# Reordering of the stage-one software pipeline: the per-step issue order on the Activation, Vector and Tensor queues

A Trainium2 kernel in raw Bass, reviewed for correctness before it was run.

## The reference

~~~python
import numpy as np
import jax
import jax.numpy as jnp
def _softmax(x, axis=-1):
    return jax.nn.softmax(x, axis=axis)
def _gelu(x):
    return jax.nn.gelu(x, approximate=True)
def _silu(x):
    return jax.nn.silu(x)
def _sigmoid(x):
    return jax.nn.sigmoid(x)
def _layernorm(x, axis=-1, eps=1e-05):
    m = jnp.mean(x, axis=axis, keepdims=True)
    v = jnp.var(x, axis=axis, keepdims=True)
    return (x - m) / jnp.sqrt(v + eps)
def _scatter_add(tgt, idx, src, axis=0):
    return tgt.at[idx].add(src)
def _segment_sum(src, seg, n):
    return jax.ops.segment_sum(src, seg, n)
kernel_name = 'mk_seq_preln_d1_jaxref_r4_c6da50'
def setup_inputs(seed: int=0):
    np.random.seed(seed)
    _w = jnp.asarray
    def _L0_attn_setup():
        import jax, jax.numpy as jnp
        import numpy as np
        B, T, D = (4, 1024, 256)
        HD = 64
        H = D // HD
        C = 64
        key = jax.random.key(seed)
        k1, k2, k3 = jax.random.split(key, 3)
        out = jax.random.normal(k1, (B, T, D), jnp.float32)
        W_write = jax.random.normal(k2, (D, D), jnp.float32) * 0.03
        W_read = jax.random.normal(k3, (D, D), jnp.float32) * 0.03
        decay = jnp.full((H,), 4.6, jnp.float32)
        log_alpha = jnp.log(jnp.full((H,), 0.03, jnp.float32))
        return {'out': out, 'W_write': W_write, 'W_read': W_read, 'decay': decay, 'log_alpha': log_alpha}
    _L0_attn_in = _L0_attn_setup()
    def _L0_ffn_setup():
        import jax, jax.numpy as jnp
        import numpy as np
        NUM_EXPERTS = 8
        TOP_K = 2
        key = jax.random.key(seed)
        ks = jax.random.split(key, 6)
        B, S, D, F = (2, 512, 256, 1024)
        E = NUM_EXPERTS
        sd = 1.0 / np.sqrt(D)
        sf = 1.0 / np.sqrt(F)
        return {'x': jax.random.normal(ks[0], (B, S, D), dtype=jnp.float32), 'gate_w': jax.random.normal(ks[1], (E, D), dtype=jnp.float32) * sd, 'w1': jax.random.uniform(ks[2], (F, E, D), dtype=jnp.float32, minval=-sd, maxval=sd), 'b1': jax.random.uniform(ks[3], (E, F), dtype=jnp.float32, minval=-sd, maxval=sd), 'w2': jax.random.uniform(ks[4], (D, E, F), dtype=jnp.float32, minval=-sf, maxval=sf), 'b2': jax.random.uniform(ks[5], (E, D), dtype=jnp.float32, minval=-sf, maxval=sf)}
    _L0_ffn_in = _L0_ffn_setup()
    _d = {'L0_attn_out': _L0_attn_in['out'], 'L0_attn_W_write': _L0_attn_in['W_write'], 'L0_attn_W_read': _L0_attn_in['W_read'], 'L0_attn_decay': _L0_attn_in['decay'], 'L0_attn_log_alpha': _L0_attn_in['log_alpha'], 'L0_ffn_gate_w': _L0_ffn_in['gate_w'], 'L0_ffn_w1': _L0_ffn_in['w1'], 'L0_ffn_b1': _L0_ffn_in['b1'], 'L0_ffn_w2': _L0_ffn_in['w2'], 'L0_ffn_b2': _L0_ffn_in['b2']}
    _x0 = _d['L0_attn_out']
    _d['L0_attn_out'] = jax.random.normal(jax.random.fold_in(jax.random.key(seed), 1), (2, 2048, 256), dtype=_x0.dtype)
    del _x0
    return _d
def reference(L0_attn_out, L0_attn_W_write, L0_attn_W_read, L0_attn_decay, L0_attn_log_alpha, L0_ffn_gate_w, L0_ffn_w1, L0_ffn_b1, L0_ffn_w2, L0_ffn_b2):
    def _L0_attn_ref(out, W_write, W_read, decay, log_alpha):
        import jax, jax.numpy as jnp
        import numpy as np
        B, T, D = (4, 1024, 256)
        HD = 64
        H = D // HD
        C = 64
        Bb, Tt, Dd = out.shape
        d, Hh, Cc = (HD, D // HD, C)
        out32 = out.astype(jnp.float32)
        gamma = jax.nn.sigmoid(decay)
        log_gamma = jnp.log(gamma)
        v = (out32 @ W_write.T).reshape(Bb, Tt, Hh, d).transpose(0, 2, 1, 3)
        rk = out32.reshape(Bb, Tt, Hh, d).transpose(0, 2, 1, 3)
        wk = jnp.pad(rk[:, :, :-1], ((0, 0), (0, 0), (1, 0), (0, 0)))
        BH = Bb * Hh
        gamma_bh = jnp.tile(gamma, Bb)
        log_gamma_bh = jnp.tile(log_gamma, Bb)
        nC = Tt // Cc
        v_ch = v.reshape(BH, nC, Cc, d).transpose(1, 0, 2, 3)
        rk_ch = rk.reshape(BH, nC, Cc, d).transpose(1, 0, 2, 3)
        wk_ch = wk.reshape(BH, nC, Cc, d).transpose(1, 0, 2, 3)
        p = jnp.arange(Cc)
        diffs = jnp.clip(p[:, None] - 1 - p[None, :], 0)
        causal = p[:, None] > p[None, :]
        M = jnp.exp(diffs[None].astype(jnp.float32) * log_gamma_bh[:, None, None]) * causal[None]
        g_p = gamma_bh[:, None] ** p[None, :].astype(jnp.float32)
        g_w = gamma_bh[:, None] ** (Cc - 1 - p)[None, :].astype(jnp.float32)
        g_C = gamma_bh ** Cc
        def scan_fn(W, chunk):
            rk_c, wk_c, v_c = chunk
            inter = jnp.einsum('bij,bcj->bci', W, rk_c) * g_p[:, :, None]
            S = jnp.einsum('bcd,bkd->bck', rk_c, wk_c)
            intra = jnp.einsum('bck,bkd->bcd', S * M, v_c)
            W_new = g_C[:, None, None] * W + jnp.einsum('bci,bcj->bij', v_c * g_w[:, :, None], wk_c)
            return (W_new, inter + intra)
        W0 = jnp.zeros((BH, d, d), jnp.float32)
        _, reads = jax.lax.scan(scan_fn, W0, (rk_ch, wk_ch, v_ch))
        reads = reads.transpose(1, 0, 2, 3).reshape(Bb, Hh, Tt, d)
        alpha = jnp.exp(log_alpha)[None, :, None, None]
        reads = (alpha * reads).transpose(0, 2, 1, 3).reshape(Bb, Tt, Dd)
        return out + (reads @ W_read.T).astype(out.dtype)
    def _L0_ffn_ref(x, gate_w, w1, b1, w2, b2):
        import jax, jax.numpy as jnp
        import numpy as np
        NUM_EXPERTS = 8
        TOP_K = 2
        logits = jnp.einsum('bsd,ed->bse', x, gate_w)
        probs = jax.nn.softmax(logits, axis=-1)
        topk_probs, topk_idx = jax.lax.top_k(probs, TOP_K)
        oh = jax.nn.one_hot(topk_idx, NUM_EXPERTS, dtype=x.dtype)
        h = jnp.einsum('bsd,fed,bske->bskf', x, w1, oh)
        h = h + jnp.take(b1, topk_idx, axis=0)
        h = jax.nn.gelu(h)
        y = jnp.einsum('bskf,def,bske->bskd', h, w2, oh)
        y = y + jnp.take(b2, topk_idx, axis=0)
        out = jnp.sum(y * topk_probs[..., None], axis=-2)
        return out
    x = L0_attn_out
    x = x + _L0_attn_ref(_layernorm(x, axis=-1), L0_attn_W_write, L0_attn_W_read, L0_attn_decay, L0_attn_log_alpha)
    x = x + _L0_ffn_ref(_layernorm(x, axis=-1), L0_ffn_gate_w, L0_ffn_w1, L0_ffn_b1, L0_ffn_w2, L0_ffn_b2)
    return x
_drawn_inputs = setup_inputs
def setup_inputs(seed=0):
    import zlib
    import numpy as np
    out = dict(_drawn_inputs(seed))
    spreads = {'L0_attn_decay': (4.599999904632568, 0.2), 'L0_attn_log_alpha': (-3.5065579414367676, 0.2)}
    factors = {'L0_ffn_b1': 8.0, 'L0_ffn_b2': 8.0}
    for name, (base, spread) in spreads.items():
        noise = np.random.default_rng([zlib.crc32(name.encode()), seed]).standard_normal(out[name].shape)
        drawn = base * np.exp(spread * noise) if base else spread * noise
        out[name] = jnp.asarray(drawn.astype(out[name].dtype))
    for name, factor in factors.items():
        out[name] = (out[name] * factor).astype(out[name].dtype)
    return out
~~~

## The kernel before

This version passed the check below.

Parts that the change does not touch are left out, as marked.

~~~python
from contextlib import ExitStack
import numpy as np
import concourse.bass as bass
from concourse import mybir
F32 = mybir.dt.float32
F16 = mybir.dt.float16
BF16 = mybir.dt.bfloat16
I32 = mybir.dt.int32
U32 = mybir.dt.uint32
ALU = mybir.AluOpType
ACT = mybir.ActivationFunctionType
AX = mybir.AxisListType
P = 128
B, T, D = 2, 2048, 256
H, HD = 4, 64
E, F = 8, 1024
KD = D // P
MF = F // P
NCH = T // P
TOK = B * T
EPS = 1e-5
TILE = 256
SQ = 32
NQ = P // SQ
CAP = TILE + TOK
HALF = TILE // 2
NW = -(-(2 * TOK - E * (TILE - 1)) // TILE)
NN = (2 * TOK - NW * TILE + E * (HALF - 1)) // HALF
NT = NW + NN
ROW = D + E + 1
WSCALE = 64.0
PIECE = 1024
NPIECE = E * 4
EW = 4 * 2 * PIECE
HIGH_LOW = ((0, 0), (0, 1), (1, 0))
LAG = 5
ROWS = 4
FIRST = 3
TRIPLES = NPIECE - 2 * (NCH - FIRST)
NE = 4
NF = NW - NE
WIDE = [i < NE or i % 2 == 0 for i in range(NT)]
assert NF == NN and sum(WIDE) == NW
GROUP = [sum(4 if w else 2 for w in WIDE[:i]) for i in range(NT + 1)]
UNIT = [sum(2 if w else 1 for w in WIDE[:i]) for i in range(NT + 1)]
NG = GROUP[NT]
GROUP_TILE = [i for i in range(NT) for _ in range(GROUP[i], GROUP[i + 1])]
STARTS = {GROUP[i]: i for i in range(2, NT)}
UNIT_TILE = [i for i in range(NT) for _ in range(UNIT[i], UNIT[i + 1])]
CONST = {}
# ... lines 51 to 56 left out
NCONST = _at
# ... lines 58 to 80 left out
def build(nc, x, w_write, w_read, decay, log_alpha, gate_w, experts, b1, b2, const, out):
    with ExitStack() as ctx:
        def sb(name, shape, dt=F32):
            return ctx.enter_context(nc.sbuf_tensor(name, shape, dt))
        def sem(name):
            return ctx.enter_context(nc.semaphore(name))
        sent = nc.dram_tensor("sent_rows", (E * CAP, ROW), F32, kind="Internal").ap()
# ... lines 88 to 125 left out
        ARENA = 13144
# ... lines 127 to 187 left out
        psum = ctx.enter_context(nc.psum_tensor("psum", [P, 8, 512], F32))
# ... lines 189 to 214 left out
        S = {n: sem(n) for n in (
# ... lines 216 to 424 left out
        def _(a):
# ... lines 426 to 444 left out
            def split_high(j):
                a.wait_ge(w_in[j % 4], 16 * (j // 4 + 1))
                reached(a, "wlo_done", j - 1)
                a.activation(halves[:, j * 2 * PIECE:j * 2 * PIECE + PIECE], weights[:, (j + 1) * PIECE:(j + 2) * PIECE],
                             ACT.Copy, scale=WSCALE).then_inc(S["whi_done"], 1)
            def normed_transposed(m):
                reached(a, "mT_ps", m)
                reached(a, "logit_ps", m - 1)
                a.activation(xmT.rearrange("p b k t -> p (b k t)"), ps_mT.rearrange("p b k t -> p (b k t)"),
                             ACT.Copy).then_inc(S["mT_done"], 1)
            def high_tile(i):
# ... lines 456 to 458 left out
                a.activation(turned[:, i % 2, 0, :, 0:n].rearrange("p k (g t) -> p k g t", t=SQ),
                             tileT[:, 0:KD * n].rearrange("p (g k t) -> p k g t", k=KD, t=SQ),
                             ACT.Copy).then_inc(S2["thi_done"], 1)
            def exponential(m):
                reached(a, "shifted_done", m)
                a.activation(shifted, shifted, ACT.Exp).then_inc(S["exp_done"], 1)
            def normalise(m):
                reached(a, "shift2_done", m)
                if m < 2:
                    a.wait_ge(setup_dve, 14)
                scattered(a, m - ROWS)
                for b in range(B):
                    last = a.activation(row[:, m % ROWS, b, 0:D], res_of(m)[:, b], ACT.Identity, scale=rs2[:, b:b + 1],
                                        bias=shift2[:, b:b + 1])
                last.then_inc(S["xm_done"], 1)
            def chunk_keys(m):
                s = m % 2
                reached(a, "xn_done", m)
                reached(a, "state_ps", m - 2)
                for h in range(H):
                    d = slice(h * HD, (h + 1) * HD)
                    last = a.activation(keys[:, s, :, d], xn[:, s, :, d], ACT.Copy,
                                        scale=decayK[:, h:h + 1])
                last.then_inc(S["keys_done"], 1)
            def chunk_values(m):
                reached(a, "val_ps", m)
                reached(a, "state_ps", m - 1)
                reached(a, "read_ps", m - 1)
                a.activation(vals, ps_val, ACT.Copy, scale=1.0 / WSCALE).then_inc(S["val_done"], 1)
            def chunk_normalise(m):
                s = m % 2
                reached(a, "shift1_done", m)
                reached(a, "keys_done", m - 2)
                reached(a, "xT_ps", m - 2)
                for b in range(B):
                    last = a.activation(xn[:, s, b], xt[:, s, b], ACT.Identity, scale=rs1[s][:, b:b + 1],
                                        bias=shift1[s][:, b:b + 1])
                last.then_inc(S["xn_done"], 1)
            def reads_high(m):
                s = m % 2
                reached(a, "read_ps", m)
                reached(a, "proj_ps", m - 1)
                a.activation(readsT[:, s, :, :, 1:P + 1].rearrange("p b k t -> p (b k) t"),
                             ps_read.rearrange("p b k t -> p (b k) t"), ACT.Copy)
                a.activation(readsT[:, 1 - s, :, :, 0:1].rearrange("p b k t -> p (b k) t"),
                             ps_read[:, :, :, P - 1:P].rearrange("p b k t -> p (b k) t"),
                             ACT.Copy).then_inc(S["read_done"], 1)
            def chunk_high(m):
                s = m % 2
                reached(a, "xT_ps", m)
                reached(a, "score_ps", m - 2)
                reached(a, "val_ps", m - 2)
                a.activation(xnT[:, 0, s, :, :, 0:P].rearrange("p b k t -> p (b k) t"),
                             ps_xT_of(m).rearrange("p b k t -> p (b k) t"), ACT.Copy).then_inc(S["xT_done"], 1)
            def last_column(m):
                if m < NCH:
                    reached(a, "xT_ps", m)
                reached(a, "read_ps", m - 3)
                s = (m - 1) % 2
                for k in range(KD):
                    src = zcol[:, 0:B] if m == NCH else ps_xT_of(m)[:, :, k, 0:1]
                    a.activation(queries[:, s, :, k, P - 1:P], src, ACT.Copy, scale=decayQ[:, k, P - 1:P])
                src = zcol[:] if m == NCH else ps_xT_of(m)[:, :, :, 0:1].rearrange("p b k t -> p (b k) t")
                a.activation(xnT[:, 0, s, :, :, P:P + 1].rearrange("p b k t -> p (b k) t"), src,
                             ACT.Copy).then_inc(S["xcol_done"], 1)
            def chunk_residual(m):
                s = m % 2
                reached(a, "gain1_done", m)
                loaded(a, x1_out[s], m - 4, s)
                for b in range(B):
                    last = a.activation(res_of(m)[:, b], xt[:, s, b], ACT.Identity, scale=gain1[s][:, b:b + 1],
                                        bias=shift1[s][:, b:b + 1])
                last.then_inc(S["res_done"], 1)
            def step(n):
                if active(n, 1):
                    chunk_high(n - 1)
                if 1 < n <= NCH + 1:
                    last_column(n - 1)
                for j in splits(n)[0:1]:
                    split_high(j)
                if active(n, 1):
                    chunk_residual(n - 1)
                if active(n, 4):
                    normed_transposed(n - 4)
                if 1 <= n < NCH:
                    chunk_keys(n - 1)
                if active(n, 2):
                    chunk_values(n - 2)
                if active(n, 5):
                    exponential(n - 5)
                for j in splits(n)[1:]:
                    split_high(j)
                if active(n, 0):
                    chunk_normalise(n)
                if n == NCH + 1:
                    high_tile(0)
                if active(n, 2):
                    reads_high(n - 2)
                if active(n, 3):
                    normalise(n - 3)
            chunk_high(0)
            chunk_high(1)
            a.wait_ge(setup_act, 6)
            last_column(1)
            decay_table()
            chunk_keys(0)
            chunk_values(0)
            chunk_normalise(2)
            chunk_keys(1)
            reads_high(0)
            stage_one(step, 3)
            def gelu(g):
                i = GROUP_TILE[g]
                came(a, "h_ps", g)
                if g == GROUP[i]:
                    came(a, "prep_done", i)
                if g == 0:
                    reached(a, "read_ps", NCH - 1)
                    reached(a, "state_ps", NCH - 2)
                came(a, "split_done", g - 2)
                n = rows_of(i)
                per = 2 * TILE // n
                for m in range(per):
                    mm = per * (g - GROUP[i]) + m
                    last = a.activation(act[:, g % 2, m * n:(m + 1) * n], ps_h[:, g % 2, m * n:(m + 1) * n],
                                        ACT.Gelu_apprx_tanh, scale=1.0 / WSCALE, bias=b1_cur[:, i % 2, mm:mm + 1])
                last.then_inc(S2["act_done"], 1)
            def scale(i):
                for u in units(i):
                    came(a, "ybias_done", u)
                    a.activation(yout[:, u % 4], yout[:, u % 4], ACT.Copy,
                                 scale=gate_cur[:, u % 8:u % 8 + 1]).then_inc(S2["yout_done"], 1)
            normed_transposed(NCH - 2)
            exponential(NCH - 3)
            exponential(NCH - 2)
            gelu(0)
            normalise(NCH - 1)
            gelu(1)
            high_tile(1)
            normed_transposed(NCH - 1)
            gelu(2)
            exponential(NCH - 1)
            for g in range(3, NG + 3):
                if g < NG:
                    gelu(g)
                if g + 3 in STARTS:
                    high_tile(STARTS[g + 3])
                i = GROUP_TILE[g - 3]
                if g - 3 == GROUP[i + 1] - 1:
                    scale(i)
        @block.vector
        def _(v):
            v.memset(ones16[:], 1.0).then_inc(setup_dve, 1)
            def split_low(j):
                reached(v, "whi_done", j)
                v.scalar_tensor_tensor(out=halves[:, j * 2 * PIECE + PIECE:(j + 1) * 2 * PIECE],
                                       in0=weights[:, (j + 1) * PIECE:(j + 2) * PIECE], scalar=WSCALE,
                                       in1=halves[:, j * 2 * PIECE:j * 2 * PIECE + PIECE], op0=ALU.mult,
                                       op1=ALU.subtract).then_inc(S["wlo_done"], 1)
            def moments(n):
                reached(v, "stats1_done", n)
                reached(v, "ve1_done", n - 1)
                for b in range(B):
                    last = v.bn_aggr(moments1[:, b], stats1[:, b])
                last.then_inc(S["moments1_done"], 1)
            def largest(m):
                reached(v, "logit_done", m)
                for b in range(B):
                    last = v.max(top[:, b], logit[:, b])
                last.then_inc(S["top_done"], 1)
                reached(v, "top_done", m)
# ... lines 630 to 633 left out
                last.then_inc(S["top_at_done"], 1)
            def choose(m):
                reached(v, "top_at_done", m)
                v.tensor_tensor(pick[:], const_of("experts").unsqueeze(1).unsqueeze(1).to_broadcast([P, B, 2, E]),
# ... lines 638 to 666 left out
                                    ALU.add).then_inc(S["slot_i_done"], 1)
            def residual(m):
                reached(v, "proj_ps", m)
                reached(v, "res_done", m)
                v.tensor_tensor(res_of(m), ps_proj, res_of(m), ALU.add).then_inc(S["x1_done"], 1)
            def residual_stats(m):
                reached(v, "moments2_done", m - 1)
                reached(v, "x1_done", m)
                for b in range(B):
                    last = v.bn_stats(stats2[:, b], res_of(m)[:, b])
                last.then_inc(S["stats2_done"], 1)
            def residual_moments(m):
                reached(v, "stats2_done", m)
                reached(v, "ve2_done", m - 1)
                for b in range(B):
                    last = v.bn_aggr(moments2[:, b], stats2[:, b])
                last.then_inc(S["moments2_done"], 1)
            def logits(m):
                reached(v, "logit_ps", m)
                reached(v, "top_at_done", m - 1)
                v.tensor_copy(logit, ps_logit).then_inc(S["logit_done"], 1)
            def chunk_stats(m):
                s = m % 2
                reached(v, "moments1_done", m - 1)
                loaded(v, x_in[s], m, s)
                for b in range(B):
                    last = v.bn_stats(stats1[:, b], xt[:, s, b])
                last.then_inc(S["stats1_done"], 1)
            def carry(m):
                reached(v, "state_ps", m)
                reached(v, "read_ps", m)
                reached(v, "state_done", m - 1)
                for k in range(KD):
                    last = v.scalar_tensor_tensor(out=state[:, :, k], in0=state[:, :, k], scalar=decayC[:, k:k + 1],
                                                  in1=ps_state[:, :, k], op0=ALU.mult, op1=ALU.add)
                last.then_inc(S["state_done"], 1)
            def chunk_low(m):
                s = m % 2
                reached(v, "xT_done", m)
                reached(v, "xcol_done", m - 1)
                last = v.tensor_tensor(xnT[:, 1, s, :, :, 0:P].rearrange("p b k t -> p (b k) t"),
                                       ps_xT_of(m).rearrange("p b k t -> p (b k) t"),
                                       xnT[:, 0, s, :, :, 0:P].rearrange("p b k t -> p (b k) t"),
                                       ALU.subtract)
                if m > 0:
                    last = v.tensor_tensor(xnT[:, 1, 1 - s, :, :, P:P + 1].rearrange("p b k t -> p (b k) t"),
                                           ps_xT_of(m)[:, :, :, 0:1].rearrange("p b k t -> p (b k) t"),
                                           xnT[:, 0, 1 - s, :, :, P:P + 1].rearrange("p b k t -> p (b k) t"),
                                           ALU.subtract)
                last.then_inc(S["xlo_done"], 1)
            def weigh_scores(m):
                reached(v, "score_ps", m)
                reached(v, "read_ps", m - 1)
                for b in range(B):
                    last = v.tensor_tensor(scores[:, b].rearrange("p s k t -> p s (k t)"), ps_score[:, :, b],
                                           decayM[:].rearrange("p s k t -> p s (k t)"), ALU.mult)
                last.then_inc(S["score_done"], 1)
            def chunk_queries(m):
                s = m % 2
                if m == 0:
                    v.wait_ge(setup_act, 6)
                reached(v, "read_ps", m - 2)
                for b in range(B):
                    last = v.tensor_tensor(queries[:, s, b, :, 0:P - 1], ps_xT_of(m)[:, b, :, 1:P],
                                           decayQ[:, :, 0:P - 1], ALU.mult)
                last.then_inc(S["queries_done"], 1)
            def step(n):
                if n == NCH:
                    early()
                if active(n, 0):
                    chunk_stats(n)
                if active(n, 3):
                    carry(n - 3)
                if active(n, 0):
                    moments(n)
                if active(n, 5):
                    largest(n - 5)
                if active(n, 1):
                    chunk_low(n - 1)
                if n == NCH + 1:
                    reached(v, "xcol_done", NCH - 1)
                    v.tensor_copy(xnT[:, 1, (NCH - 1) % 2, :, :, P:P + 1].rearrange("p b k t -> p (b k) t"),
                                  zcol[:]).then_inc(S["xlo_done"], 1)
                if active(n, 5):
                    choose(n - 5)
                if active(n, 3):
                    residual(n - 3)
                for j in splits(n)[0:1]:
                    split_low(j)
                if active(n, 2):
                    weigh_scores(n - 2)
                if active(n, 3):
                    residual_stats(n - 3)
                if active(n, 1):
                    chunk_queries(n - 1)
                if active(n, 5):
                    weigh_gates(n - 5)
                if active(n, 3):
                    residual_moments(n - 3)
                if n == NCH + 1:
                    turn(0)
                if active(n, 5):
                    place(n - 5)
                for j in splits(n)[1:]:
                    split_low(j)
                if n == NCH + 1:
                    low_tile(0)
                if active(n, 4):
                    logits(n - 4)
            count = [0]
            def link(ins):
                count[0] += 1
                ins.then_inc(table_step, 1)
                v.wait_ge(table_step, count[0])
            tiles, ends, firsts, spare = (tab[:, i * E:(i + 1) * E] for i in range(4))
            t_shift, t_exp, t_begin, t_off, t_end, t_first, t_own, t_base, t_start = (
                tab[:, 4 * E + i * NF:4 * E + (i + 1) * NF] for i in range(9))
            def count_tiles(rows, steps, n):
                c3 = cmp[:, 0:E * n].rearrange("p (e j) -> p e j", e=E)
                link(v.tensor_tensor(c3, rows.unsqueeze(2).to_broadcast([P, E, n]),
                                     const_of(steps).unsqueeze(1).to_broadcast([P, E, n]), ALU.is_gt))
                link(v.tensor_reduce(tiles, c3, AX.X, ALU.add))
                c4 = cmp[:, 0:E * E].rearrange("p (e j) -> p e j", e=E)
                link(v.tensor_tensor(c4, tiles.unsqueeze(1).to_broadcast([P, E, E]),
                                     const_of("upto").rearrange("p (e j) -> p e j", e=E), ALU.mult))
                link(v.tensor_reduce(ends, c4, AX.X, ALU.add))
            def early():
                reached(v, "base_done", NCH - LAG - 1)
                link(v.scalar_tensor_tensor(out=spare, in0=base[:], scalar=float(1 - TILE), in1=const_of("region"),
                                            op0=ALU.add, op1=ALU.subtract))
                count_tiles(spare, "step", TOK // TILE)
                t = slice(0, NE)
                tileno = const_of("tile")[:, t]
                c5 = cmp[:, 0:NE * E].rearrange("p (t e) -> p t e", t=NE)
                spread = ends.unsqueeze(1).to_broadcast([P, NE, E])
                link(v.tensor_tensor(c5, tileno.unsqueeze(2).to_broadcast([P, NE, E]), spread, ALU.is_ge))
                v.tensor_reduce(t_exp[:, t], c5, AX.X, ALU.add)
                v.tensor_tensor(spare, ends, tiles, ALU.subtract)
                c6 = cmp2[:, 0:NE * E].rearrange("p (t e) -> p t e", t=NE)
                link(v.tensor_tensor(c6, c5, spread, ALU.mult))
                v.tensor_scalar(t_base[:, t], t_exp[:, t], float(CAP), float(TILE), ALU.mult, ALU.add)
                v.tensor_scalar(spare, spare, float(NE), None, ALU.min)
                link(v.tensor_reduce(t_begin[:, t], c6, AX.X, ALU.max))
                v.tensor_scalar(firsts, ends, float(NE), None, ALU.min)
                link(v.tensor_tensor(t_off[:, t], tileno, t_begin[:, t], ALU.subtract))
                v.tensor_tensor(firsts, firsts, spare, ALU.subtract)
                link(v.scalar_tensor_tensor(out=t_start[:, t], in0=t_off[:, t], scalar=float(TILE), in1=t_base[:, t],
                                            op0=ALU.mult, op1=ALU.add))
                v.scalar_tensor_tensor(out=firsts, in0=firsts, scalar=float(TILE), in1=const_of("region"),
                                       op0=ALU.mult, op1=ALU.add)
                v.tensor_copy(tile_exp_i[:, t], t_exp[:, t])
                link(v.tensor_copy(tile_row_i[:, t], t_start[:, t]))
                v.sem_inc(early_done, 1)
            spread = lambda x: x.unsqueeze(1).to_broadcast([P, NF, E])
            c5, c6, c7 = (c[:, 0:NF * E].rearrange("p (t e) -> p t e", e=E) for c in (cmp, cmp2, cmp3))
            def count_wide():
                reached(v, "base_done", NCH - 1)
                link(v.tensor_tensor(spare, base[:], firsts, ALU.subtract))
                link(v.tensor_scalar(spare, spare, float(1 - TILE), None, ALU.add))
                count_tiles(spare, "step", TOK // TILE)
            def table_wide():
                tileno = const_of("tile")
                link(v.tensor_tensor(c5, tileno.unsqueeze(2).to_broadcast([P, NF, E]), spread(ends), ALU.is_ge))
                v.tensor_reduce(t_exp, c5, AX.X, ALU.add)
                v.tensor_tensor(spare, ends, tiles, ALU.subtract)
                v.scalar_tensor_tensor(out=c7, in0=c5, scalar=float(E * CAP), in1=spread(firsts), op0=ALU.mult,
                                       op1=ALU.add)
                link(v.tensor_tensor(c6, c5, spread(ends), ALU.mult))
                v.tensor_reduce(t_first, c7, AX.X, ALU.min)
                v.tensor_scalar(spare, spare, float(NF), None, ALU.min)
                v.tensor_copy(tile_exp_i[:, NE::2], t_exp)
                link(v.tensor_reduce(t_begin, c6, AX.X, ALU.max))
                link(v.tensor_tensor(t_off, tileno, t_begin, ALU.subtract))
                v.tensor_scalar(tiles, ends, float(NF), None, ALU.min)
                link(v.scalar_tensor_tensor(out=t_start, in0=t_off, scalar=float(TILE), in1=t_first, op0=ALU.mult,
                                            op1=ALU.add))
                v.tensor_tensor(tiles, tiles, spare, ALU.subtract)
                link(v.tensor_copy(tile_row_i[:, NE::2], t_start))
                v.sem_inc(wide_done, 1)
            def count_half():
# ... lines 847 to 892 left out
            def turn(i):
# ... lines 894 to 896 left out
                v.transpose(tileT[:, w], tile_rows[:, i % 2, w]).then_inc(S2["turned_done"], 1)
            def low_tile(i):
                came(v, "thi_done", i)
                n = rows_of(i)
# ... lines 901 to 985 left out
            moments(2)
            chunk_queries(0)
            mask_decay()
            weigh_scores(0)
            chunk_queries(1)
            stage_one(step, 3)
            m = NCH - 3
            residual(NCH - 1)
            residual_stats(NCH - 1)
            residual_moments(NCH - 1)
            largest(m)
            choose(m)
            weigh_gates(m)
            place(m)
            logits(m + 1)
            largest(m + 1)
            choose(m + 1)
            prepare(0)
            weigh_gates(m + 1)
            place(m + 1)
            split(0)
            turn(1)
            logits(m + 2)
            largest(m + 2)
            choose(m + 2)
            split(1)
            low_tile(1)
            weigh_gates(m + 2)
            place(m + 2)
            prepare(1)
            split(2)
            for g in range(3, NG + 3):
# ... lines 1018 to 1024 left out
                if g + 3 in STARTS:
                    low_tile(STARTS[g + 3])
                if g + 2 in STARTS:
                    prepare(STARTS[g + 2])
# ... lines 1029 to 1039 left out
        def _(pe):
# ... lines 1041 to 1063 left out
            def score_experts(m):
# ... lines 1065 to 1071 left out
                last.then_inc(S["logit_ps"], 1)
            def rank(m):
                reached(pe, "mask_done", m)
                if m == 0:
# ... lines 1076 to 1085 left out
                reached(pe, "xn_done", m)
                if m != 1:
                    reached(pe, "queries_done", m - 1)
                for b in range(B):
                    for k in range(KD):
                        last = pe.transpose(ps_xT_of(m)[:, b, k], xn[:, s, b, k * P:(k + 1) * P], ident)
                last.then_inc(S["xT_ps"], 1)
            def weigh(m):
                s = m % 2
                reached(pe, "xlo_done", m + 1)
                reached(pe, "score_done", m - 1)
                for b in range(B):
                    for side in range(2):
                        d = slice(side * HD, (side + 1) * HD)
                        for k in range(KD):
                            for at, (x, y) in enumerate(HIGH_LOW):
                                last = pe.matmul(ps_score[:, side, b, k * P:(k + 1) * P],
                                                 xnT[d, x, s, b, k, 0:P], xnT[d, y, s, b, k, 1:P + 1],
                                                 start=(at == 0), stop=(at == 2))
                last.then_inc(S["score_ps"], 1)
            def values(m):
                s = m % 2
                reached(pe, "xlo_done", m + 1)
                reached(pe, "val_done", m - 1)
                if m == 0:
                    pe.wait_ge(setup_dve, 14)
                for b in range(B):
                    for at, (k, x, w) in enumerate(three):
                        last = pe.matmul(ps_val[:, b], xnT[:, x, s, b, k, 1:P + 1], wwT16[:, w, k],
                                         start=(at == 0), stop=(at == len(three) - 1))
                last.then_inc(S["val_ps"], 1)
            def reads(m):
                s = m % 2
                reached(pe, "val_done", m)
                reached(pe, "state_done", m - 1)
                reached(pe, "queries_done", m)
                if m == 0:
                    pe.wait_ge(setup_pool, 2)
                reached(pe, "score_done", m)
                reached(pe, "read_done", m - 1)
                for b in range(B):
                    for k in range(KD):
                        for side in range(2):
                            h = 2 * k + side
                            pe.matmul(ps_read[side * HD:(side + 1) * HD, b, k], vals[:, b, h * HD:(h + 1) * HD],
                                      scores[:, b, side, k], start=(b == 0 and k == 0), stop=True,
                                      skip_group_check=True)
                for b in range(B):
                    for k in range(KD):
                        for side in range(2):
                            d = slice(side * HD, (side + 1) * HD)
                            last = pe.matmul(ps_read[d, b, k], state[d, b, k], queries[d, s, b, k],
                                             start=False, stop=True, skip_group_check=True)
                last.then_inc(S["read_ps"], 1)
            def states(m):
                s = m % 2
                reached(pe, "keys_done", m)
                for b in range(B):
                    for h in range(H):
                        d, cols = slice(h % 2 * HD, (h % 2 + 1) * HD), slice(h * HD, (h + 1) * HD)
                        last = pe.matmul(ps_state[d, b, h // 2], keys[:, s, b, cols], vals[:, b, cols],
                                         start=True, stop=True)
                last.then_inc(S["state_ps"], 1)
            def step(n):
                if active(n, 1):
                    turn_chunk(n - 1)
                if active(n, 3):
                    project(n - 3)
                if active(n, 4):
                    turn_normed(n - 4)
                if active(n, 2):
                    weigh(n - 2)
                if active(n, 2):
                    values(n - 2)
                if active(n, 4):
                    score_experts(n - 4)
                if active(n, 5):
                    rank(n - 5)
                if active(n, 2):
                    reads(n - 2)
                if 2 <= n <= NCH:
                    states(n - 2)
            pe.wait_ge(setup_dve, 1)
            keep_warm(48)
            pe.wait_ge(const_in, 16)
            turn_chunk(0)
            turn_chunk(1)
            keep_warm(14)
            weigh(0)
            values(0)
            reads(0)
            states(0)
            stage_one(step, 3)
            def w1_of(e, k, lo, m):
                return halves[:, bass.ds(e * EW + ((2 * k + lo) * PIECE + m * P), P)]
            def w2_of(e, m):
                both_halves = halves[:, bass.ds(e * EW + (2 * (2 + m // 4) * PIECE + m % 4 * D), 2 * PIECE)]
                return both_halves.rearrange("p (l c) -> p l c", l=2)[:, :, 0:D]
            e_of = {}
            def load_experts(i):
                k = min(NE, NT - i)
                _, got = nc.values_load_multi_w_load_instructions(
                    tile_exp_i[0:1, i:i + k], engines=(mybir.EngineType.PE,), min_val=0, max_val=E - 1,
                    skip_runtime_bounds_check_because="the table holds a minimum with the last expert")
                for n, e in enumerate(got):
                    e_of[i + n] = e
            def pair(f, z):
                if f is not None:
                    i = GROUP_TILE[f]
                    n = rows_of(i)
                    per = 2 * TILE // n
                    if f == 0:
                        pe.wait_ge(early_done, 1)
                        reached(pe, "wlo_done", NPIECE - 1)
                        load_experts(0)
                    if f == GROUP[i]:
                        came(pe, "tlo_done", i)
                    came(pe, "act_done", f - 2)
                if z is not None:
                    t = GROUP_TILE[z]
                    per_z = 1 if WIDE[t] else 2
                    cols = rows_of(t)
                for r in range(4):
                    if f is not None:
                        for mm, k in [(r // 2, r % 2)] if WIDE[i] else [(r, 0), (r, 1)]:
                            for at, (lo, part) in enumerate(((0, 0), (0, 1), (1, 0))):
                                last = pe.matmul(ps_h[:, f % 2, mm * n:(mm + 1) * n],
                                                 w1_of(e_of[i], k, lo, per * (f - GROUP[i]) + mm),
                                                 turned[:, i % 2, part, k, 0:n],
                                                 start=(k == 0 and at == 0), stop=(k == KD - 1 and at == 2))
                        if r == 3:
                            last.then_inc(S2["h_ps"], 1)
                    if z is not None:
                        if r == 0:
                            came(pe, "split_done", z)
                            if z == GROUP[t]:
                                came(pe, "ybias_done", UNIT[t + 1] - 5)
                        mm, c = (r // 2, r % 2) if WIDE[t] else (r, 0)
                        m = mm + (z - GROUP[t]) * (2 * TILE // cols)
                        to = ps_y[UNIT[t] % 4 if c == 0 else (UNIT[t] + 1) % 4]
                        at = slice(mm * cols + c * P, mm * cols + (c + 1) * P)
                        pe.matmul(to, h_hi[:, z % 4, at], w2_of(e_of[t], m), start=(m == 0), stop=(m == MF - 1),
                                  skip_group_check=True)
                        last = pe.matmul(to[:, 0], h_lo[:, z % 4, at], w2_of(e_of[t], m)[:, 0], start=False,
                                         stop=(m == MF - 1), skip_group_check=True)
                        if r == 3:
                            last.then_inc(S2["l2_done"], 1)
            pair(0, None)
            turn_normed(NCH - 2)
            project(NCH - 1)
            score_experts(NCH - 2)
            rank(NCH - 3)
            pair(1, None)
            rank(NCH - 2)
            pair(2, None)
            turn_normed(NCH - 1)
            pair(3, 0)
            score_experts(NCH - 1)
            pair(4, 1)
            rank(NCH - 1)
            for g in range(5, NG + 3):
                i = GROUP_TILE[min(g, NG - 1)]
# ... lines 1248 to 1252 left out
def kernel(L0_attn_out, L0_attn_W_write, L0_attn_W_read, L0_attn_decay, L0_attn_log_alpha,
# ... lines 1254 to 1274 left out
    args = [nc.dram_tensor(f"in_{n}", v.shape, mybir.dt.from_np(v.dtype), kind="ExternalInput").ap()
            for n, v in arrays.items()]
    out = nc.dram_tensor("out", (TOK + TILE, D), F32, kind="ExternalOutput").ap()
# ... lines 1278 to 1281 left out
~~~

## The change

The change rearranges the calls inside the `step(n)` functions of the attention stage on the Activation, Vector and Tensor queues, so that each in-order queue meets its inputs closer to the moment they become ready. Routing work (`largest`, `choose`, `exponential`, `rank`) moves earlier, and the long score product and its masking move later. `states` is issued ahead of `reads` so that the Tensor queue has work while the masked scores are being prepared. The bodies of the helpers and their semaphore waits stay as they were.

~~~diff
--- before.py
+++ after.py
@@ -529,34 +529,34 @@
                     last = a.activation(res_of(m)[:, b], xt[:, s, b], ACT.Identity, scale=gain1[s][:, b:b + 1],
                                         bias=shift1[s][:, b:b + 1])
                 last.then_inc(S["res_done"], 1)
             def step(n):
+                if 1 < n <= NCH + 1:
+                    last_column(n - 1)
                 if active(n, 1):
                     chunk_high(n - 1)
-                if 1 < n <= NCH + 1:
-                    last_column(n - 1)
                 for j in splits(n)[0:1]:
                     split_high(j)
                 if active(n, 1):
                     chunk_residual(n - 1)
-                if active(n, 4):
-                    normed_transposed(n - 4)
+                if active(n, 5):
+                    exponential(n - 5)
                 if 1 <= n < NCH:
                     chunk_keys(n - 1)
                 if active(n, 2):
                     chunk_values(n - 2)
-                if active(n, 5):
-                    exponential(n - 5)
+                if active(n, 4):
+                    normed_transposed(n - 4)
                 for j in splits(n)[1:]:
                     split_high(j)
                 if active(n, 0):
                     chunk_normalise(n)
                 if n == NCH + 1:
                     high_tile(0)
+                if active(n, 3):
+                    normalise(n - 3)
                 if active(n, 2):
                     reads_high(n - 2)
-                if active(n, 3):
-                    normalise(n - 3)
             chunk_high(0)
             chunk_high(1)
             a.wait_ge(setup_act, 6)
             last_column(1)
@@ -734,46 +734,46 @@
                 if n == NCH:
                     early()
                 if active(n, 0):
                     chunk_stats(n)
+                if active(n, 5):
+                    largest(n - 5)
                 if active(n, 3):
                     carry(n - 3)
                 if active(n, 0):
                     moments(n)
                 if active(n, 5):
-                    largest(n - 5)
+                    choose(n - 5)
                 if active(n, 1):
                     chunk_low(n - 1)
                 if n == NCH + 1:
                     reached(v, "xcol_done", NCH - 1)
                     v.tensor_copy(xnT[:, 1, (NCH - 1) % 2, :, :, P:P + 1].rearrange("p b k t -> p (b k) t"),
                                   zcol[:]).then_inc(S["xlo_done"], 1)
-                if active(n, 5):
-                    choose(n - 5)
+                if active(n, 1):
+                    chunk_queries(n - 1)
                 if active(n, 3):
                     residual(n - 3)
                 for j in splits(n)[0:1]:
                     split_low(j)
-                if active(n, 2):
-                    weigh_scores(n - 2)
                 if active(n, 3):
                     residual_stats(n - 3)
-                if active(n, 1):
-                    chunk_queries(n - 1)
                 if active(n, 5):
                     weigh_gates(n - 5)
                 if active(n, 3):
                     residual_moments(n - 3)
                 if n == NCH + 1:
                     turn(0)
+                if active(n, 2):
+                    weigh_scores(n - 2)
                 if active(n, 5):
                     place(n - 5)
+                if active(n, 4):
+                    logits(n - 4)
+                if n == NCH + 1:
+                    low_tile(0)
                 for j in splits(n)[1:]:
                     split_low(j)
-                if n == NCH + 1:
-                    low_tile(0)
-                if active(n, 4):
-                    logits(n - 4)
             count = [0]
             def link(ins):
                 count[0] += 1
                 ins.then_inc(table_step, 1)
@@ -1153,19 +1153,19 @@
                     project(n - 3)
                 if active(n, 4):
                     turn_normed(n - 4)
                 if active(n, 2):
+                    values(n - 2)
+                if active(n, 2):
                     weigh(n - 2)
-                if active(n, 2):
-                    values(n - 2)
+                if active(n, 5):
+                    rank(n - 5)
+                if 2 <= n <= NCH:
+                    states(n - 2)
                 if active(n, 4):
                     score_experts(n - 4)
-                if active(n, 5):
-                    rank(n - 5)
                 if active(n, 2):
                     reads(n - 2)
-                if 2 <= n <= NCH:
-                    states(n - 2)
             pe.wait_ge(setup_dve, 1)
             keep_warm(48)
             pe.wait_ge(const_in, 16)
             turn_chunk(0)
~~~

## The check

The check is the build for the chip, then a run in the instruction-level simulator with its race detector on. The run must end, and the outputs must be finite and agree with the reference within bounds. The ways it can end:

A. it passes
B. a data race: two accesses to the same memory (SBUF, PSUM or DRAM) that nothing orders, a PSUM bank conflict among them
C. a semaphore race: a wait that different increments can meet, or an increment or clear that is not ordered with a wait and can change what the wait sees
D. deadlock or hang: instructions wait on each other for ever, whether the build finds the cycle, the simulator stops, or the run times out
E. NaN or inf turns up in an output or on the way
F. wrong values: finite, but they differ from the reference by more than the check allows
G. a read of memory that was never written or still holds another tile's data, or an access out of bounds
H. the build refuses the kernel: no space, an operand or instruction that the hardware rules do not allow, or a check of the builder such as low-precision accumulation
I. the chip stops the program with an error

## The review, before the run

Only call order changes, so the risk lies in helpers that relied on a wait made by an earlier neighbour on the same queue. The helpers below are checked for inherited waits.

**PE: `states(m)` now before `reads(m)` (least trusted).** `states` has a single wait, `reached(pe, "keys_done", m)`. It reads `keys[:, s, b, cols]` and `vals[:, b, cols]`, and writes `ps_state`. The wait for `vals`, `reached(pe, "val_done", m)`, is in `reads(m)`. In the old order `reads` came first, so `states` inherited it.

The new order is `values`, `weigh`, `rank`, `states`, `score_experts`, `reads`. Candidates that could still imply `val_done(m)` before `states(m)`, with m = n-2:
- `values(m)` waits `xlo_done` m+1 and `val_done` m-1, one chunk too old.
- `weigh(m)` waits `xlo_done` m+1 and `score_done` m-1. `chunk_low` depends on `xT_done` and `xcol_done`. On Activation both come before `chunk_values(n - 2)` in the step.
- `rank(n - 5)` waits `mask_done`, part of routing for a chunk three older. It is absent at n = 3 and 4.
- `keys_done` m comes from `chunk_keys(n - 2)`, issued in Activation step n-1, before `chunk_values(n - 2)` in step n.

None reaches it. At n = 3, `keys_done(1)` is met by the prologue's `chunk_keys(1)`. PE runs `values(1)`, `weigh(1)`, then `states(1)`. Activation's `chunk_values(1)` can start only after `val_ps` reaches 2, which PE posts at the end of `values(1)`.

`vals` has no chunk index, so it is one buffer. PE's read of `vals` in `states(1)` and Activation's write in `chunk_values(1)` are therefore unordered. The wait in `chunk_values` on `state_ps` m-1 covers only the previous chunk. The pattern repeats for every m from 1 to 14. Without a detector, the state update would use the previous chunk's values or a mixture.

**`ps_state` reuse.** `states(m)` also lost the inherited `state_done` m-1. This is still covered: `values(m)` waits `xlo_done` m+1, posted by `chunk_low(n - 1)`. In the Vector step that follows `carry(n - 3)`, which is `carry(m-1)`. Safe.

**`last_column` before `chunk_high`.** It has its own `xT_ps` m wait, and `read_ps` m-3 covers the column's old readers. `chunk_low` still waits for both `xT_done` and `xcol_done`. Safe.

**`chunk_queries` moved up.** It has no `xT_ps` wait but still follows `chunk_low` of the same chunk. `queries_done` therefore still tells `turn_chunk` that all readers of `ps_xT` are finished. Its `read_ps` m-2 wait is met by PE step n-1. Safe.

**`weigh_scores`, `values`/`weigh`.** Each carries its own waits (`score_ps` m and `read_ps` m-1; `xlo_done` with `val_done` or `score_done`). Safe.

**`exponential`, `normed_transposed`, `normalise`, `reads_high`.** Each names its producer. `normalise(n - 3)` needs Vector work that depends on `project(n - 3)`, not on `reads(n - 2)`. No cycle.

**Deadlock with the weight splits.** The later `split_low` calls now follow `logits(n - 4)`. That needs `score_experts(n - 4)`, hence `normed_transposed(n - 4)`, which Activation issues before its remaining `split_high` calls. At n = 17 `low_tile(0)` now precedes those splits. Three pieces there would form a cycle through `high_tile(0)`. `TRIPLES` = 32 - 2·13 = 6 implies 13 splitting steps from `FIRST` = 3, so n = 3 to 15, and none at 17. `splits` itself is not shown.

**Counts, shapes, dtypes.** Each helper still runs for the same chunks with the same increments. No operand, tile or semaphore was added. PSUM sharing among the state, logit and rank areas is not visible; a conflict there would be the same class of failure.

The race detector should stop on `vals` at the first full step, ahead of any comparison of outputs.

Chances: A 4%, B 87%, C 1%, D 3%, E 0.5%, F 3.5%, G 0.5%, H 0.3%, I 0.2%.

Forecast: B.

## The result

The version failed with a data race.

~~~text
RaceCondition: Single-core race (core 0)
READ(arena) without proper synchronization with prior op WRITE(arena) which is Activation instruction #42, but this READ is only synchronized with Activation instructions through #34.
Prior Instruction I-3813 : ACT Activation wait:S[read_ps]>=1 out=[dt.float32@arena_set+5128:[[13144, 128], [1, 512]]] in=[dt.float32@psum_set+1024:[[4096, 128], [1, 512]], 0, 0.015625, 0] func=ActivationFunctionType.Copy  update:S[val_done]++1
Current Instruction I-9560 :  PE Matmult wait:S[keys_done]>=2 out=[dt.float32@psum_set+3072:[[4096, 64], [1, 64]]] in=[dt.float32@arena_set+5128:[[13144, 128], [1, 64]], dt.float32@arena_set+3592:[[13144, 128], [1, 64]]] start_tensor_calc=True stop_tensor_calc=True tile_size=(128, 64) tile_position=(0, 0) 
~~~

## The repair

A later version passed the same check. Against the failing version:

~~~diff
--- before.py
+++ after.py
@@ -1133,18 +1133,20 @@
                 for b in range(B):
                     for k in range(KD):
                         for side in range(2):
                             d = slice(side * HD, (side + 1) * HD)
                             last = pe.matmul(ps_read[d, b, k], state[d, b, k], queries[d, s, b, k],
                                              start=False, stop=True, skip_group_check=True)
                 last.then_inc(S["read_ps"], 1)
             def states(m):
                 s = m % 2
+                reached(pe, "val_done", m)
+                reached(pe, "state_done", m - 1)
                 reached(pe, "keys_done", m)
                 for b in range(B):
                     for h in range(H):
                         d, cols = slice(h % 2 * HD, (h % 2 + 1) * HD), slice(h * HD, (h + 1) * HD)
                         last = pe.matmul(ps_state[d, b, h // 2], keys[:, s, b, cols], vals[:, b, cols],
                                          start=True, stop=True)
                 last.then_inc(S["state_ps"], 1)
             def step(n):
                 if active(n, 1):
~~~

## Why

**The fault.** In the Tensor queue's `step(n)` the change issues `states(n - 2)` ahead of `reads(n - 2)`. `states(m)` reads `vals[:, b, cols]`, but its only wait is `reached(pe, "keys_done", m)`. The wait that covers `vals`, `reached(pe, "val_done", m)`, stands in `reads(m)`. While `reads` came first on the same in-order queue, `states` was protected by it. After the swap nothing earlier in the step stands in for it.

**The two instructions.** The prior one copies 512 columns from PSUM to the arena with scale 0.015625, which is 1/64, and raises `val_done`. That is `a.activation(vals, ps_val, ACT.Copy, scale=1.0 / WSCALE)` in `chunk_values`. Its `read_ps>=1` comes from `reached(a, "read_ps", m - 1)`, so m = 1. The current one is a matmul waiting for `keys_done>=2`. It reads arena offset 5128, where the copy wrote, and writes 64 columns of PSUM. That is `states(1)`, in step n = 3. `states(0)` is safe because the prologue still issues `reads(0)` first.

**Order of events at n = 3.** PE runs `values(1)`, which raises `val_ps`, then `weigh(1)`, then `states(1)`. After `val_ps`, Activation may run `chunk_values(1)`. From there the two engines proceed independently.

**"Through #34".** The latest Activation work that PE knows of comes through `xlo_done`. `values(m)` waits for index m+1, and `chunk_low(2)` waits for `xT_done`, posted by `chunk_high(2)`. Counting on from `chunk_high(2)` in Activation's step 3 gives one `split_high`, two activations of `chunk_residual(2)`, four of `chunk_keys(2)`, then `chunk_values(1)`. That is eight further on, matching #34 and #42. The count assumes that `splits(3)` is not empty and that waits are not numbered; those lines are left out.

**The repair.** `reached(pe, "val_done", m)` in `states` removes the race. It makes PE wait for the increment attached to the very activation that writes `vals`. This is a cure, not a way to quiet the check. It adds no cycle: `chunk_values(m)` needs `val_ps` for m, posted earlier in the same PE step, and `state_ps` and `read_ps` for m-1, posted in the step before (in the prologue for m = 1). The run of the repaired version ended, which agrees.

`reached(pe, "state_done", m - 1)` concerns another buffer, `ps_state`, which `carry(m-1)` must finish reading before `states(m)` overwrites it. This wait was also inherited from `reads`. In the order shown it is already implied: Vector issues `carry(n - 3)` before `chunk_low(n - 1)`, and `values(n - 2)` waits for that `chunk_low`. It makes the dependence explicit but has nothing to do with the reported message. The repair with the `val_done` line alone was not run.

The repaired version differs from the failing one in these two lines only. All the other reorderings on Activation, Vector and PE therefore pass the check as they stand once these two waits are present; none of them needed a repair.

**Not settled.** The run stopped at the first trip. By the code as printed the same gap exists for m = 1 to 14; from m = 3 on `rank(n - 5)` also precedes `states`, and the lines that post its `mask_done` are left out. The message names the write as the prior op, so it does not show that a stale value was actually read, and no output comparison was reached.

## On a chip

Yes, it can do harm: if `states(m)` overtakes `chunk_values(m)` it folds the previous chunk's values, or a mixture, into the carried state, and nothing in the code shown would report it. Whether it happens depends on timing, since at least the 24 matmuls of `weigh(m)` lie between `val_ps` and `states(m)`. This rests on the code and on the Trainium skill's page "Trainium Architecture — The Big Picture", which calls engines independent and unsynchronized access to the same memory a real hazard; no run on a chip is shown.

## The review in hindsight

The review named the fault and the letter. The deciding step was to list what `states` waits for itself, notice that its wait on `vals` had been inherited from `reads`, and test the candidates it listed for an implied `val_done(m)`. Its remark that on Activation the producers behind `xlo_done` "come before `chunk_values(n - 2)` in the step" agrees with the message, whose synchronization ends eight Activation instructions short of the write. It also separated the lost `state_done` wait, which is still implied, from the lost `val_done` wait, which is not.

One sentence claims too much: "Without a detector, the state update would use the previous chunk's values or a mixture." The order is merely not enforced. `weigh(1)` issues 2·2·2·3 = 24 matmuls between `values(1)` and `states(1)`, and the message lists the write as the earlier op. "Could" is what the code supports.

## What to carry to other kernels

When calls are reordered on an in-order queue, list, for each helper that now has different calls ahead of it (not just the ones that were moved), the buffers it reads and writes, and check that it waits itself for each producer or previous reader. A wait made by a neighbour protects a helper only while that neighbour is issued first. If a wait is lost, trace whether another semaphore still implies it: a signal from the same producer engine counts only if it is raised at or after the write in question.
